# A change to a kernel

A Trainium2 kernel in raw Bass. Each change is traced through the code before it is run; then its result is given, and at the end why.

## The inputs

The reference program's inputs, by name, type and shape:

~~~text
L0_attn_x: float32 [16, 256, 128]
L0_attn_qkv_w: float32 [128, 384]
L0_attn_qkv_b: float32 [384]
L0_attn_out_w: float32 [128, 128]
L0_attn_out_b: float32 [128]
L0_attn_g_attn: float32 [128]
L0_attn_b_attn: float32 [128]
L0_attn_g1: float32 [128]
L0_attn_b1: float32 [128]
L0_attn_g2: float32 [128]
L0_attn_b2: float32 [128]
L0_attn_w_ctx: float32 [128, 128]
L0_attn_w_x: float32 [128, 128]
L0_attn_b_inl: float32 [128]
L0_attn_ff_w1: float32 [128, 512]
L0_attn_ff_b1: float32 [512]
L0_attn_ff_w2: float32 [512, 128]
L0_attn_ff_b2: float32 [128]
L0_ffn_up: float32 [8, 256, 128]
L0_ffn_gate: float32 [8, 256, 128]
L0_ffn_down: float32 [8, 128, 256]
L0_ffn_router: float32 [8, 128]
L0_ffn_w_up_s: float32 [256, 128]
L0_ffn_w_gate_s: float32 [256, 128]
L0_ffn_w_down_s: float32 [128, 256]
L0_c: float32 [16, 128]
L0_wmod: float32 [128, 768]
L1_attn_Wp: float32 [128, 40]
L1_attn_bp: float32 [40]
L1_attn_Wv: float32 [128, 128]
L1_attn_Wo: float32 [128, 128]
L1_ffn_router_w: float32 [128, 8]
L1_ffn_up_w: float32 [7, 128, 512]
L1_ffn_gate_w: float32 [7, 128, 512]
L1_ffn_down_w: float32 [7, 512, 128]
L1_ffn_shared_up_w: float32 [128, 512]
L1_ffn_shared_gate_w: float32 [128, 512]
L1_ffn_shared_down_w: float32 [512, 128]
L1_c: float32 [16, 128]
L1_wmod: float32 [128, 768]
~~~

## The kernel

This version passes the check below. Parts that the changes do not touch are left out, as marked.

~~~python
import concourse.bass as bass
from concourse import mybir
from contextlib import ExitStack
FP32 = mybir.dt.float32
BF16 = mybir.dt.bfloat16
ALU = mybir.AluOpType
ACT = mybir.ActivationFunctionType
AX_X = mybir.AxisListType.X
P = 128
BATCH, SEQ, D = 16, 256, 128
TOK = BATCH * SEQ
CH = 512
NCH = TOK // CH
BPC = CH // SEQ
# ... lines 15 to 18 left out
STEPS, DT = 8, 0.1
# ... lines 20 to 23 left out
TILES = TOK // P
# ... lines 25 to 27 left out
TURNED = D + 8
RING, OUTS = 12, 8
SQ = P // 32
def adaln_kernel(nc, a):
    ctx = ExitStack()
    with ctx:
# ... lines 34 to 37 left out
        X = sb("X", [P, TOK])
        H = sb("H", [P, TILES * TURNED])
        N = sb("N", [P, TOK])
        ATT = sb("ATT", [P, TOK])
        XS = sb("XS", [P, TOK])
# ... lines 43 to 45 left out
        center = sb("center", [P, P])
# ... lines 47 to 52 left out
        before = sb("before", [P, P])
# ... lines 54 to 71 left out
        vb = sb("vb", [P, 2, D])
        cT = sb("cT", [P, 2, BATCH])
        sc = sb("sc", [P, 2, BATCH])
        wmod = sb("wmod", [P, 2, 6 * D])
        mod = sb("mod", [P, 2, 6, BATCH])
        gsg = sb("gsg", [P, 4, BATCH])
        gab = sb("gab", [P, 4, BATCH])
        g1s = sb("g1s", [P, 2])
        wpv = sb("wpv", [P, HEADS1 * DEPTH + D])
        bp = sb("bp", [P, 2, HEADS1 * DEPTH])
        wo1 = sb("wo1", [P, 2, D])
        region = sb("region", [P, 2 * (E0 + 1) * HID0])
        VAW = 2 * HEADS0 * 32 + 32
        va1 = region[:, 0:8 * HEADS1 * 32].rearrange("p (a n h c) -> p a n h c", a=4, n=2, c=32)
        up0 = region[:, 0:(E0 + 1) * HID0].rearrange("p (e h) -> p e h", e=E0 + 1)
        gate0 = region[:, (E0 + 1) * HID0:].rearrange("p (e h) -> p e h", e=E0 + 1)
        down0 = sb("down0", [P, E0 + 1, HID0 // P, D])
        up1 = H[:, 0:(E1 + 1) * HID1].rearrange("p (e h) -> p e h", e=E1 + 1)
        gate1 = ATT[:, 0:(E1 + 1) * HID1].rearrange("p (e h) -> p e h", e=E1 + 1)
        down1 = XS[:, 0:(E1 + 1) * HID1].rearrange("p (e j d) -> p e j d", e=E1 + 1, d=D)
        turnw = sb("turnw", [P, 2, TURNED])
        sqb = sb("sqb", [P, 4, CH])
        rsb = sb("rsb", [P, 4, CH])
        xnb = sb("xnb", [P, 4, CH])
        qm = sb("qm", [P, 3, 4, SEQ])
        kf = sb("kf", [P, 3, SEQ])
# ... lines 98 to 103 stand in the diff
        qs = sb("qs", [P, 2, SEQ])
        av = [sqb[:, (b + 1) % 2, :] for b in range(BATCH)]
        rec, ao = rsb[:, 0, :], xnb[:, 0, :]
        lf, lw = qm[:, :, 0:2, :], qm[:, :, 2:4, :]
        av1, rec1, ao1 = sqb[:, 0:2, :], rsb[:, 0:2, :], xnb[:, 0, :]
        pw = sb("pw", [P, 2, 4, 3 * P])
        wgate, wup = [pw[:, :, :, :].rearrange("p w u t -> p (w u t)")[:, 2 * FF * n:2 * FF * (n + 1)]
                      .rearrange("p (b h) -> p b h", b=2) for n in range(2)]
        zb = sb("zb", [P, 2 * HEADS1 * DEPTH])
        ez = sb("ez", [P, 2 * HEADS1 * DEPTH])
        pq = sb("pq", [P, 2 * HEADS1, DEPTH, 2])
        levels = [None, None] + [sb(f"level{d}", [P, 2 * HEADS1, 2 ** d]) for d in range(2, DEPTH + 1)]
        def table(x, n):
            return x[:, n * 256:(n + 1) * 256].rearrange("p (t e) -> p t e", e=8)
        qm_flat = qm[:, :, :, :].rearrange("p a g t -> p (a g t)")
        pr_flat = pr[:, :]
        less, expl, cand, runs = [table(qm_flat, n) for n in range(4)]
        runs = runs.rearrange("p t e -> p (t e)").rearrange("p (e t) -> p e t", e=8)
        onehot = qm_flat[:, 1024:1152].bitcast(BF16).rearrange("p (t e) -> p t e", e=8)
        steps8 = pr_flat[:, 0:320]
        place = table(pr_flat, 2)
        small = sb("small", [P, 8, 40])
        pos = sb("pos", [P, TILES], mybir.dt.int32)
        eid = sb("eid", [P, 40], mybir.dt.int32)
        padded = sb("padded", [P, 16], mybir.dt.int32)
        slot_in = sb("slot_in", [P, RING, ROW])
        slot_out = xnb[:, 2:4, :].rearrange("p a (b d) -> p (a b) d", d=D)
        rows = [x[:, 0:TILES * TURNED].rearrange("p (t c) -> p t c", c=TURNED) for x in (H, region)]
        sorted_rows = [nc.dram_tensor(f"sorted_rows{l}", (SLOTS * P, ROW), FP32) for l in range(2)]
        token_rows = [nc.dram_tensor(f"token_rows{l}", (TOK + SLOTS * P, D), FP32) for l in range(2)]
        PS = ctx.enter_context(nc.psum_tensor("PS", [P, 8, CH], FP32))
# ... lines 135 to 139 left out
        credit = sem("credit")
        mod_silu, mod_ps, mod_step = sem("mod_silu"), sem("mod_ps"), sem("mod_step")
        ln_cen, ln_sq, ln_var, ln_lv, ln_rs, ln_xn, ln_out = [sem("ln_" + n) for n in ("cen", "sq", "var", "lv", "rs", "xn", "out")]
        a_qkps, a_k, a_q, a_vps, a_va = [sem("a_" + n) for n in ("qkps", "k", "q", "vps", "va")]
        a_s, a_mx, a_st, a_sp, a_mt, a_m = [sem("a_" + n) for n in ("s", "mx", "st", "sp", "mt", "m")]
        a_t, a_p, a_cut, a_av, a_cp, a_sh = [sem("a_" + n) for n in ("t", "p", "cut", "av", "cp", "sh")]
        a_moved = [sem(f"a_moved{n}") for n in range(2)]
        a_inv, a_on, a_pj, a_att, a_h = [sem("a_" + n) for n in ("inv", "on", "pj", "att", "h")]
        i_p, i_u, i_d, i_v, i_x, i_h, i_w = [sem("i_" + n) for n in ("p", "u", "d", "v", "x", "h", "w")]
        f_h, f_g, f_y, f_hy, f_x = [sem("f_" + n) for n in ("h", "g", "y", "hy", "x")]
        b_zv, b_z, b_va, b_ez, b_lv, b_lt, b_lf, b_w, b_lw, b_st = [
            sem("b_" + n) for n in ("zv", "z", "va", "ez", "lv", "logits", "lf", "w", "lw", "st")]
        b_s, b_p, b_cut, b_av, b_cp, b_sh, b_inv, b_on, b_pj, b_x = [
            sem("b_" + n) for n in ("s", "p", "cut", "av", "cp", "sh", "inv", "on", "pj", "x")]
        RS = [{n: sem(f"r{l}_{n}") for n in (
            "xt", "s_gate", "onehot", "counts", "step", "pos",
            "dispatched", "s_up", "s_silu", "s_hidden", "s_sum", "s_x",
            "back", "x")} for l in range(2)]
        slot_sems = {n: sem("r_" + n) for n in ("xt_even", "xt_odd", "eid", "xk", "xf", "gate", "up", "wgate", "wup", "silu", "hidden", "down", "y")}
        r_load, r_sent = [sem(f"r_load{n}") for n in range(RING)], [sem(f"r_sent{n}") for n in range(RING)]
        for l in range(2):
            RS[l].update(slot_sems, load=r_load, sent=r_sent)
        chunk_in = [sem(f"chunk_in{n}") for n in range(NCH)]
        r_fill, r_fix = sem("r_fill"), sem("r_fix")
        st_out = sem("st_out")
        va_ones, wo_zero = sem("va_ones"), sem("wo_zero")
# ... lines 166 to 172 stand in the diff
        TURNS = [range(3 * h, min(3 * h + 3, TILES)) for h in range(-(-TILES // 3))]
        TAKEN = [len(TURNS[n::2]) for n in range(2)]
        A_PST, A_PSO, A_PSM = 3, 6, 7
        A_UNITS = 8 * BATCH
        A_LAG = 11
        A_CUT = 160
        A_STEPS = 8 * (BATCH + 2)
        F_H, F_Y = 6, 7
        def u_bank(q):
            return 4 + (q % 4 if q < 4 * STEPS else q % 2)
        NORM_STEPS = {8 * (b + 3) + (5 if b < BATCH - 3 else 2) if b < BATCH - 2 else 8 * (b + 2) + 6: b for b in range(BATCH)}
        OUT_STEPS = {8 * (b + 3) + 7 if b < BATCH - 3 else 8 * (b + 3) + 3 if b < BATCH - 2 else 8 * (b + 2) + 7: b
                     for b in range(BATCH)}
        SPREAD_BY_DMA = BATCH - 2
        SPREAD_STEPS = {8 * (b + 2) + 5: b for b in range(SPREAD_BY_DMA, BATCH)}
        LOG_STEPS = {8 * (b + 3) if b < BATCH - 2 else 8 * (b + 2) + 5: b for b in range(BATCH)}
        EXP_STEPS = {8 * (b + 3) + (2 if b < BATCH - 3 else 0) if b < BATCH - 2 else 8 * (b + 2) + 5: b for b in range(BATCH)}
        RESIDUAL_STEPS = {8 * (b + 4) + 2 if b < BATCH - 3 else 8 * (b + 3) + (5 if b < BATCH - 2 else 1): b
                          for b in range(BATCH - 1)}
        B_PSO, B_PSX = 6, 7
        ZV = HEADS1 * DEPTH + D
        LN_EXP = "natural_log_exp_and_others"
        LN_MODA0, LN_ATTN, LN_G1, LN_G2, LN_MODB0, LN_MODA1, LN_MODB1 = range(7)
        LNO = 4
        LD_A, LD_M0 = (7 + HEADS0) * 16, 12 * 16
        LD_L1 = (4 + HEADS1) * 16
        MOE = [dict(l=0, E=E0, NH=HID0 // P, HID=HID0, up=up0, gate=gate0, down=down0, cap=E0 - 1, ln=LN_MODB0),
               dict(l=1, E=E1, NH=HID1 // P, HID=HID1, up=up1, gate=gate1, down=down1, cap=E1 - 1, ln=LN_MODB1)]
# ... lines 201 to 206 left out
        def _(sp):
            def tokens(k):
                s = slice(k * CH, (k + 1) * CH)
                sp.dma_start(X[:, s], a["xT"][:, s]).then_inc(chunk_in[k], 16)
            sp.dma_start(center[:, :], a["center"]).then_inc(ld_s, 16)
# ... lines 212 to 220 left out
            for dst, src in ((wqkv, a["wqkv"]), (vb, a["vb"]), (qmask, a["qmask"]),
                             (ident, a["ident"]), (identb, a["identb"]), (maskqk, a["maskqk"]),
                             (maskkq, a["maskkq"])):
                sp.dma_start(dst[...], src).then_inc(ld_a, 16)
# ... lines 225 to 228 left out
            for dst, src in ((wctx, a["wctx"]), (wx, a["wx"]), (w1, a["w1"]), (w2, a["w2"]), (b1c, a["b1c"])):
                sp.dma_start(dst[...], src).then_inc(ld_b, 16)
            for dst, src in ((down0, a["down0"]), (turnw[:, 0, 0:D], a["ident"]), (turnw[:, 0, D:], a["rw0"]),
                             (rank, a["rank"]), (before, a["before"]), (ones, a["ones"]), (upto, a["upto"]),
                             (tile_starts, a["tile_starts"]), (tile_ids, a["tile_ids"]), (token_ids, a["token_ids"])):
                sp.dma_start(dst[...], src).then_inc(ld_m0, 16)
            for dst, src in ((wpv[:, 0:HEADS1 * DEPTH], a["wp"]), (wpv[:, HEADS1 * DEPTH:], a["wv1"]), (bp[:, :, :], a["bp"]),
                             (prefix[:, :], a["prefix"])):
                sp.dma_start(dst, src).then_inc(ld_l1, 16)
# ... lines 238 to 253 left out
            for dst, src in ((up0, a["up0"]), (gate0, a["gate0"])):
                sp.dma_start(dst, src).then_inc(ld_m0, 16)
            sp.wait_ge(i_h, NCH)
            for dst, src in ((gate1, a["gate1"]), (down1, a["down1"])):
                sp.dma_start(dst, src).then_inc(ld_m1, 16)
# ... lines 259 to 261 left out
                for k in range(SLOTS_AT[l]):
                    r = k % RING
                    if k >= RING:
                        sp.wait_ge(q["xk"], l * SLOTS + k - RING + 1)
                        sp.wait_ge(q["y"], l * SLOTS + k - RING + 1)
                        sp.wait_ge(q["sent"][r], of_slot(l, k - RING))
                    sp.dma_start(slot_in[:, r, :], sorted_rows[l][k * P:(k + 1) * P, :]).then_inc(q["load"][r], 16)
            def returned(l):
                q = RS[l]
                sp.wait_ge(q["s_x"], NCH - 1)
                for r in range(RING):
                    sp.wait_ge(q["sent"][r], 16 * sum(n[r] for n in LOADS_AT[:l + 1]))
                for n in range(NCH):
                    if n == NCH - 1:
                        sp.wait_ge(q["s_up"], NCH * MOE[l]["NH"])
                    sp.dma_start(N[:, n * CH:(n + 1) * CH].rearrange("p (n d) -> p n d", d=D),
                                 token_rows[l][n * CH:(n + 1) * CH, :].rearrange("(n p) d -> p n d", p=P)
                                 ).then_inc(chunk_in[n], 16)
            tiles(0)
            sp.dma_start(up1, a["up1"]).then_inc(ld_m1, 16)
            returned(0)
            tiles(1)
            returned(1)
            for t in range(NCH):
                sp.wait_ge(RS[1]["x"], t + 1)
                sp.dma_start(a["out"][:, t * CH:(t + 1) * CH], X[:, t * CH:(t + 1) * CH]).then_inc(st_out, 16)
# ... lines 288 to 300 stand in the diff
                    t = 8 * call + k
                    pe.wait_ge(ln_sq, t + 1)
                    pe.wait_ge(ln_lv, t + 3 - len(at[1]))
                    nc.tensor.matmul(PS[:, at[1][k % len(at[1])], :], meanm[:, :], sqb[:, k % 4, :],
                                     start=True, stop=True).then_inc(ln_var, 1)
                    if k + 2 < last:
                        centre(k + 2)
                    if between:
                        between(k)
            def modulation(l):
                pe.wait_ge(ld_c[l], 32)
                pe.wait_ge(mod_silu, 4)
                for m in range(6):
                    c = (l * 6 + m) * BATCH
                    last = nc.tensor.matmul(PS[:, 7, c:c + BATCH], wmod[:, l, m * D:(m + 1) * D], sc[:, l, :],
                                            start=True, stop=True)
                last.then_inc(mod_ps, 1)
            pe.wait_ge(ld_s, 32)
            pe.wait_ge(credit, 2)
            ln(LN_MODA0, X, lambda k: pe.wait_ge(chunk_in[k], 16),
               lambda k: modulation(0) if k == 0 else modulation(1) if k == 6 else None)
            def idle(n, bank, width=CH):
                for _ in range(n):
                    nc.tensor.matmul(PS[:, bank, 0:width], center[:, :], wmod[:, 0, 0:width], start=True, stop=True)
            def project_qk(b):
                if b:
# ... lines 327 to 335 left out
            ln(LN_ATTN, H, lambda k: pe.wait_ge(ln_out, LNO + k + 1), first_batch)
            def project_v(b):
                if b >= 4:
                    pe.wait_ge(a_att, 2 * (b - 3))
                elif b:
# ... lines 341 to 347 left out
            def out_columns(first, last):
                for c in range(2):
                    m = nc.tensor.matmul(PS[:, A_PSM, SEQ + first:SEQ + last], wout[:, c, :], ao[:, c * SEQ + first:c * SEQ + last],
# ... lines 351 to 363 left out
            def out_project(b):
# ... lines 365 to 367 left out
                elif b == BATCH - 4:
# ... lines 369 to 372 left out
            def row_scores(t, n, low):
# ... lines 374 to 379 left out
                else:
                    if t < 2:
                        pe.wait_ge(ln_xn, 8 * LN_ATTN + 10 + t)
# ... lines 383 to 385 left out
            def minus_maxima(v):
                b, g, pair = v // 8, v % 8 // 2, (2 * (v % 2), 2 * (v % 2) + 1)
                if v == 0:
                    pe.wait_ge(mod_step, 11)
                    pe.wait_ge(ln_xn, 8 * LN_ATTN + 12)
# ... lines 391 to 450 left out
                    idle(3, 0)
                if u == 1 and 1 <= b <= BATCH:
                    transpose_maxima(b - 1)
                if u == 3 and b < BATCH:
                    project_v(b)
                if u == 5 and b + 1 < BATCH:
                    project_qk(b + 1)
                if t in OUT_STEPS:
                    out_project(OUT_STEPS[t])
            idle(1, 0)
            pe.wait_ge(a_h, BATCH)
            ln(LN_G1, H)
            pe.wait_ge(ld_b, 80)
            pe.wait_ge(i_w, 1)
            def pull(q):
                half, n, k = q // (4 * STEPS), q // 4 % STEPS, q % 4
                s = slice((4 * half + k) * CH, (4 * half + k + 1) * CH)
                if n == 0:
                    if half:
                        pe.wait_ge(i_u, q - 3)
                    else:
                        pe.wait_ge(ln_out, LNO + 8 * LN_G1 + k + 1)
                        pe.wait_ge(ln_xn, 8 * LN_G1 + k + 9)
                    nc.tensor.matmul(PS[:, k, :], wctx[:, :], ATT[:, s], start=True, stop=False)
                    nc.tensor.matmul(PS[:, k, :], wxs[:, :], XS[:, s], start=False, stop=True).then_inc(i_p, 1)
                else:
# ... lines 477 to 485 stand in the diff
                    pe.wait_ge(ln_out, LNO + 8 * LN_G2 + t + 1)
                if j:
                    pe.wait_ge(f_g, j + 4)
                else:
                    pe.wait_ge(ln_xn, 8 * LN_G2 + 8)
                nc.tensor.matmul(PS[:, F_H, :], w1[:, j % 4 * P:(j % 4 + 1) * P], N[:, t * CH:(t + 1) * CH],
                                 start=True, stop=True).then_inc(f_h, 1)
            def narrow(j):
                if j % 4 == 0:
                    pe.wait_ge(f_hy, j // 4 + 2)
                pe.wait_ge(f_g, j + 5)
                m = nc.tensor.matmul(PS[:, F_Y, :], w2[:, j % 4, :], sqb[:, j % 4, :], start=(j % 4 == 0), stop=(j % 4 == 3),
                                     skip_group_check=True)
# ... lines 499 to 509 stand in the diff
                pe.wait_ge(ln_out, LNO + 8 * LN_G2 + t + 1)
                for j in range(FF // P):
                    if t == NCH // 2:
                        pe.wait_ge(ln_xn, 8 * LN_G2 + 9 + j)
                    pe.wait_ge(f_g, 4 * t + j + 1)
                    nc.tensor.matmul(PS[:, j, :], w1[:, j * P:(j + 1) * P], N[:, t * CH:(t + 1) * CH],
                                     start=True, stop=True).then_inc(f_h, 1)
                pe.wait_ge(f_hy, t + 1)
                for j in range(FF // P):
                    pe.wait_ge(f_g, 4 * t + j + 5)
                    last = nc.tensor.matmul(PS[:, 4 + t % 2, :], w2[:, j, :], sqb[:, j, :],
                                            start=(j == 0), stop=(j == FF // P - 1))
                last.then_inc(f_y, 1)
            def moe(c):
                E, NH, HID, l = c["E"], c["NH"], c["HID"], c["l"]
                up, gate, down, q = c["up"], c["gate"], c["down"], RS[c["l"]]
                down_f = (down[:, :, :, :] if l == 0 else down).rearrange("p e j d -> p (e j d)")
                def route(k):
                    pe.wait_ge(ln_out, LNO + 8 * c["ln"] + k + 1)
                    for h in turned_by(k):
                        if h >= 3:
                            pe.wait_ge(q["xt_even" if h % 2 else "xt_odd"], l * TAKEN[(h - 3) % 2] + (h - 3) // 2 + 1)
                        for i, t in enumerate(TURNS[h]):
                            m = nc.tensor.matmul(PS[:, XT[h % 3], i * TURNED:(i + 1) * TURNED], N[:, t * P:(t + 1) * P],
                                                 turnw[:, l, :], start=True, stop=True)
                        m.then_inc(q["xt"], 1)
                ln(c["ln"], X, c["ready_pe"], lambda k: route(k - 3) if k >= 3 else None, at=LN_AT3)
                for k in range(NCH - 3, NCH):
                    route(k)
                def shared_in(j):
                    x = N[:, j // NH * CH:(j // NH + 1) * CH]
# ... lines 541 to 624 left out
            def turn_back(l, k):
# ... lines 626 to 629 left out
                for n in range(4):
                    m = nc.tensor.transpose(PS[:, 6 + k % 2, n * P:(n + 1) * P], N[:, k * CH + n * P:k * CH + (n + 1) * P],
# ... lines 632 to 644 left out
            ln(LN_MODA1, X, residual_ready)
            pe.wait_ge(ld_l1, LD_L1)
            pe.wait_ge(va_ones, 7)
            def project_zv(b):
# ... lines 649 to 653 left out
                for n in range(2):
                    last = nc.tensor.matmul(PS[:, 4, n * ZV:(n + 1) * ZV], N[:, b * SEQ + n * P:b * SEQ + (n + 1) * P], wpv[:, :],
                                            start=True, stop=True)
                last.then_inc(b_zv, 1)
            def transpose_leaves(b):
# ... lines 659 to 661 left out
                for g in range(2):
                    for n in range(2):
                        h = n * HEADS1 + 4 * g
                        last = nc.tensor.transpose(PS[:, 5, g * SEQ + n * P:g * SEQ + (n + 1) * P],
                                                   levels[DEPTH][:, h:h + 4, :].rearrange("p h l -> p (h l)"), ident[:, :])
                last.then_inc(b_lt, 1)
# ... lines 668 to 686 left out
            def weigh_wave(b, g):
# ... lines 688 to 694 left out
                for k in range(2):
                    for u in range(4):
                        last = nc.tensor.matmul(PS[32 * u:32 * u + 32, B_PSO, c + P * k:c + SEQ],
# ... lines 698 to 700 left out
                last.then_inc(b_av, 1)
            def out_project1(b):
# ... lines 703 to 705 left out
                for g in range(2):
                    last = nc.tensor.matmul(PS[:, B_PSX, 0:SEQ], wo1[:, g, :], ao1[:, g * SEQ:(g + 1) * SEQ],
                                            start=(g == 0), stop=(g == 1))
                last.then_inc(b_pj, 1)
# ... lines 710 to 739 left out
        def _(act):
# ... lines 741 to 748 left out
            def ln(call, between=None, at=LN_AT, late=False, first=0, last=NCH, ahead=None):
                def square(k):
                    act.wait_ge(ln_cen, 8 * call + k + 1)
                    nc.scalar.activation(sqb[:, k % 4, :], PS[:, at[0][k % len(at[0])], :], ACT.Square).then_inc(ln_sq, 1)
                square(first)
                square(first + 1)
                if ahead:
                    ahead()
                for k in range(first, last):
                    t = 8 * call + k
                    act.wait_ge(ln_var, t + 1)
                    nc.scalar.activation(rsb[:, k % 4, :], PS[:, at[1][k % len(at[1])], :], ACT.Ln, bias=EPS).then_inc(ln_lv, 1)
                    if k + 2 < last and not late:
                        square(k + 2)
                    act.wait_ge(ln_lv, t + 3)
                    nc.scalar.activation(rsb[:, k % 4, :], rsb[:, k % 4, :], ACT.Exp, scale=-0.5).then_inc(ln_rs, 1)
                    if k + 2 < last and late:
                        square(k + 2)
                    if between:
                        between(k)
            nc.scalar.preload_act_table_set(LN_EXP)
            ln(LN_MODA0, ahead=exp_c)
# ... lines 771 to 778 left out
            ln(LN_ATTN, lambda k: take_qk(0) if k == 5 else None)
# ... lines 780 to 809 left out
            def add_bias(b, first, last):
                return nc.scalar.activation(ATT[:, b * SEQ + first:b * SEQ + last], PS[:, A_PSM, SEQ + first:SEQ + last],
                                            ACT.Identity, bias=col(C_OUTB))
            for t in range(A_STEPS):
                b, u, v = t // 8, t % 8, t - A_LAG
                if 0 <= v < A_UNITS:
                    exps(v)
                if u == 1 and 1 <= b <= BATCH:
                    copy_maxima(b - 1)
                if t in LOG_STEPS:
                    log_sums(LOG_STEPS[t])
                if t in EXP_STEPS:
                    exp_sums(EXP_STEPS[t])
                if u == 4 and b >= 2:
                    keep_weighed(b - 2)
                if u == 5 and b + 1 < BATCH:
                    take_qk(b + 1)
                if t in OUT_STEPS:
                    act.wait_ge(a_pj, OUT_STEPS[t] + 1)
                    if OUT_STEPS[t] < BATCH - 3:
                        add_bias(OUT_STEPS[t], 0, A_CUT).then_inc(a_att, 1)
                    else:
                        add_bias(OUT_STEPS[t], 0, SEQ).then_inc(a_att, 2)
            ln(LN_G1)
            def bend(q):
                act.wait_ge(i_p, q + 1)
                if 4 <= q < 4 * STEPS:
                    act.wait_ge(i_v, q - 3)
# ... lines 838 to 844 stand in the diff
                if j % 4 == 0:
                    act.wait_ge(f_y, j // 4 + 1)
                nc.scalar.activation(sqb[:, j % 4, :], PS[:, bank, :], ACT.Gelu, bias=b1c[:, j % 4:j % 4 + 1]).then_inc(f_g, 1)
            for q in range(4 * STEPS):
                bend(q)
            nc.scalar.preload_act_table_set(LN_EXP)
            ln(LN_G2, at=LN_AT_U, last=NCH // 2)
            nc.scalar.preload_act_table_set("gelu_and_others")
            for j in range(2 * STEPS):
                bend(4 * STEPS + 2 * j)
                gelu(j, F_H)
                bend(4 * STEPS + 2 * j + 1)
            nc.scalar.preload_act_table_set(LN_EXP)
            act.wait_ge(f_y, NCH // 2 + 1)
            ln(LN_G2, first=NCH // 2)
            for j in range(2 * NCH, 4 * NCH):
                gelu(j, j % 4)
            def moe(c):
                NH, HID, l, q = c["NH"], c["HID"], c["l"], RS[c["l"]]
                def keep_rows(k):
                    for h in turned_by(k):
                        if h % 2:
                            act.wait_ge(q["xt"], h + 1)
                            t, n = TURNS[h][0], len(TURNS[h])
                            nc.scalar.activation(rows[l][:, t:t + n, :],
                                                 PS[:, XT[h % 3], 0:n * TURNED].rearrange("p (n d) -> p n d", d=TURNED),
                                                 ACT.Copy).then_inc(q["xt_odd"], 1)
                ln(c["ln"], lambda k: keep_rows(k - 4) if k >= 4 else None, at=LN_AT3, late=True)
# ... lines 873 to 919 left out
            ln(LN_MODA1, late=True)
# ... lines 921 to 960 left out
        def _(dve):
            nc.vector.sem_inc(ln_xn, 4)
# ... lines 963 to 968 left out
            def silu_c():
# ... lines 970 to 975 left out
                nc.vector.tensor_tensor(sc[:, :, :], sc[:, :, :], cT[:, :, :], ALU.mult).then_inc(mod_silu, 1)
            def modulate(l):
# ... lines 978 to 982 left out
                for n, m in ((0, 2), (1, 5)):
                    nc.vector.tensor_scalar(gsg[:, 2 * l + n, :], mod[:, l, m, :], 0.0, 2.0, ALU.is_ge, ALU.mult)
                    nc.vector.scalar_tensor_tensor(out=gab[:, 2 * l + n, :], in0=mod[:, l, m, :], scalar=-1.0,
                                                   in1=mod[:, l, m, :], op0=ALU.mult, op1=ALU.max)
                for m in (1, 4):
                    last = nc.vector.tensor_scalar(mod[:, l, m, :], mod[:, l, m, :], 1.0, None, ALU.add)
                last.then_inc(mod_step, 1)
# ... lines 990 to 994 left out
                nc.vector.tensor_tensor(gab[:, g, :], gsg[:, g, :], gab[:, g, :], ALU.mult).then_inc(mod_step, 1)
                dve.wait_ge(mod_step, steps + 4)
            def ln(call, dst, scale, shift, ahead=None, between=None, at=LN_AT, first=0, last=NCH, settle=True):
                def settle_chunk(k):
                    dve.wait_ge(ln_xn, 8 * call + k + 5)
                    if scale.shape[1] == 1:
                        m = nc.vector.tensor_scalar(dst[:, k * CH:(k + 1) * CH], xnb[:, k % 4, :], scale, shift,
                                                    ALU.mult, ALU.add)
                    else:
                        for b in range(BPC):
                            n = k * BPC + b
                            m = nc.vector.tensor_scalar(dst[:, n * SEQ:(n + 1) * SEQ], xnb[:, k % 4, b * SEQ:(b + 1) * SEQ],
                                                        scale[:, n:n + 1], shift[:, n:n + 1], ALU.mult, ALU.add)
                    m.then_inc(ln_out, 1)
                for k in range(first, last):
                    t = 8 * call + k
                    if ahead:
                        ahead(k)
                    dve.wait_ge(ln_rs, t + 1)
                    dve.wait_ge(ln_out, t + 1)
                    nc.vector.tensor_tensor(xnb[:, k % 4, :], PS[:, at[0][k % len(at[0])], :], rsb[:, k % 4, :],
                                            ALU.mult).then_inc(ln_xn, 1)
                    if k > first and settle:
                        settle_chunk(k - 1)
                    if between:
                        between(k)
                if settle:
                    settle_chunk(last - 1)
            silu_c()
            ln(LN_MODA0, H, mod[:, 0, 1, :], mod[:, 0, 0, :], ahead=lambda k: modulate(0) if k == 1 else None)
# ... lines 1025 to 1028 left out
            nc.vector.tensor_scalar(selb[:, :, :], qmask[:, :].rearrange("p (g o) -> p g o", o=1).to_broadcast([P, 4, P]),
                                    0.0, -1.0, ALU.is_gt, ALU.mult).then_inc(mod_step, 1)
            ln(LN_ATTN, N, col(C_GA), col(C_BA))
            def maxima(t):
# ... lines 1033 to 1035 left out
                for n in range(2):
# ... lines 1037 to 1040 left out
                    nc.vector.tensor_tensor_reduce(x[:, 0:SEQ], x[:, 0:SEQ], above[:, :], 1.0, -3e38, ALU.add, ALU.max,
                                                   mxs[:, t // 8 % 2, 1, j, g, 0:1])
                    nc.vector.tensor_tensor_reduce(x[:, SEQ:SEQ + P], x[:, SEQ:SEQ + P], above[:, P:SEQ], 1.0, -3e38,
                                                   ALU.add, ALU.max, mxs[:, t // 8 % 2, 0, j, g, 0:1]).then_inc(a_mx, 1)
            def upper(b, s):
                return high[:, b % 2, :, :].rearrange("p n (j g s) -> p n j g s", j=4, s=HD0)[:, :, :, :, s]
            def split_maxima(b):
                dve.wait_ge(a_mx, 16 * b + 16)
                nc.vector.tensor_tensor(mxs[:, b % 2, :, :, :, 1], mxs[:, b % 2, :, :, :, 0], upper(b, 0),
                                        ALU.subtract).then_inc(a_st, 1)
            def last_part(b):
                dve.wait_ge(a_st, b + 1)
                nc.vector.tensor_tensor(mxs[:, b % 2, :, :, :, 2], mxs[:, b % 2, :, :, :, 1], upper(b, 1),
# ... lines 1054 to 1064 left out
                if b:
                    dve.wait_ge(a_on, b)
                nc.vector.stream_shuffle(rec[:, :], av[b], [16 + p % 16 for p in range(32)]).then_inc(a_sh, 1)
            def normalise(b):
                dve.wait_ge(a_inv, 2 * b + 2)
                if 1 <= b < BATCH - 2:
                    dve.wait_ge(a_mt, b + 3)
                elif b:
                    dve.wait_ge(a_pj, b)
                nc.vector.tensor_tensor(ao[:, :], av[b], rec[:, :], ALU.mult).then_inc(a_on, 1)
            dve.wait_ge(va_ones, 6)
            dve.wait_ge(mod_step, 10)
            for t in range(A_STEPS):
                b, u = t // 8, t % 8
                if t in SPREAD_STEPS:
                    spread_sums(SPREAD_STEPS[t])
                if u == 4 and b < BATCH:
                    values(b)
                if t < A_UNITS:
                    maxima(t)
                if t == A_UNITS:
                    last_part(BATCH - 1)
                if t in NORM_STEPS:
                    normalise(NORM_STEPS[t])
                if u == 7 and b < BATCH:
                    split_maxima(b)
# ... lines 1091 to 1096 stand in the diff
                return q // (4 * STEPS), q // 4 % STEPS, q % 4
            def drive(q):
                half, n, k = step_of(q)
                s = slice((4 * half + k) * CH, (4 * half + k + 1) * CH)
                dve.wait_ge(i_u, q + 1)
                if n:
                    dve.wait_ge(i_x, q - 3)
                m = nc.vector.scalar_tensor_tensor(out=PS[:, u_bank(q), :] if n else V[:, s], in0=XS[:, s], scalar=-DT * DT,
                                                   in1=PS[:, u_bank(q), :], op0=ALU.mult, op1=ALU.add)
                m.then_inc(i_d if n else i_v, 1)
            def velocity(q):
                half, n, k = step_of(q)
                s = slice((4 * half + k) * CH, (4 * half + k + 1) * CH)
                if n:
                    dve.wait_ge(i_d, half * 4 * (STEPS - 1) + 4 * (n - 1) + k + 1)
                    nc.vector.scalar_tensor_tensor(out=V[:, s], in0=V[:, s], scalar=1.0 - DT, in1=PS[:, u_bank(q), :],
                                                   op0=ALU.mult, op1=ALU.add).then_inc(i_v, 1)
            def settle(c):
                s = slice(c * CH, (c + 1) * CH)
                dve.wait_ge(i_x, c // 4 * 4 * STEPS + 4 * (STEPS - 1) + c % 4 + 1)
                nc.vector.scalar_tensor_tensor(out=H[:, s], in0=XS[:, s], scalar=DT * DT, in1=H[:, s],
                                               op0=ALU.mult, op1=ALU.add).then_inc(i_h, 1)
            def feed(t, bank):
                s = slice(t * CH, (t + 1) * CH)
                dve.wait_ge(f_y, t + 2)
                nc.vector.scalar_tensor_tensor(out=H[:, s], in0=PS[:, bank, :], scalar=col(C_FB2), in1=H[:, s],
                                               op0=ALU.add, op1=ALU.add).then_inc(f_hy, 1)
                dve.wait_ge(f_hy, t + 3)
                for n in range(t * BPC, (t + 1) * BPC):
                    s = slice(n * SEQ, (n + 1) * SEQ)
                    last = nc.vector.scalar_tensor_tensor(out=X[:, s], in0=H[:, s], scalar=gab[:, 0, n:n + 1], in1=X[:, s],
                                                          op0=ALU.mult, op1=ALU.add)
                last.then_inc(f_x, 1)
            for q in range(4 * STEPS):
# ... lines 1131 to 1139 stand in the diff
                if q > 4 * STEPS:
                    velocity(q - 1)
# ... lines 1142 to 1147 stand in the diff
            velocity(STEPS * NCH - 1)
            for c in range(NCH // 2 + 2, NCH):
                settle(c)
            feed(NCH // 2 - 1, F_Y)
            ln(LN_G2, N, col(C_G2), col(C_B2), first=NCH // 2)
            for t in range(NCH // 2, NCH):
                feed(t, 4 + t % 2)
            def gated(l, n, ps):
                return nc.vector.scalar_tensor_tensor(out=X[:, n * SEQ:(n + 1) * SEQ], in0=ps,
                                                      scalar=gab[:, 2 * l + 1, n:n + 1], in1=X[:, n * SEQ:(n + 1) * SEQ],
                                                      op0=ALU.mult, op1=ALU.add)
            def moe(c):
                E, NH, HID, l, q = c["E"], c["NH"], c["HID"], c["l"], RS[c["l"]]
                def keep_rows(k):
                    for h in turned_by(k):
                        if h % 2 == 0:
                            dve.wait_ge(q["xt"], h + 1)
                            t, n = TURNS[h][0], len(TURNS[h])
                            nc.vector.tensor_copy(rows[l][:, t:t + n, :],
                                                  PS[:, XT[h % 3], 0:n * TURNED].rearrange("p (n d) -> p n d", d=TURNED)
                                                  ).then_inc(q["xt_even"], 1)
                ln(c["ln"], N, mod[:, l, 4, :], mod[:, l, 3, :],
                   between=lambda k: keep_rows(k - 4) if k >= 4 else None, at=LN_AT3)
                for k in range(NCH - 4, NCH):
                    keep_rows(k)
                dve.wait_ge(q["xt_even"], (l + 1) * TAKEN[0])
# ... lines 1174 to 1176 left out
                def shared_next(n):
                    for j in range(todo[0], min(todo[0] + n, NCH * NH)):
                        dve.wait_ge(q["s_silu"], j + 3)
                        dve.wait_ge(q["s_up"], j + 1)
                        nc.vector.tensor_tensor(rsb[:, j % 2, :], sqb[:, j % 2, :], PS[:, 2 + j % 2, :],
                                                ALU.mult).then_inc(q["s_hidden"], 1)
# ... lines 1183 to 1204 left out
                link(nc.vector.scalar_tensor_tensor(out=cand, in0=less, scalar=0.0,
                                                    in1=over(rank[:, :].rearrange("p (o e) -> p o e", o=1), T8),
                                                    op0=ALU.is_equal, op1=ALU.mult))
# ... lines 1208 to 1210 left out
                if l:
# ... lines 1212 to 1214 left out
                    link(nc.vector.tensor_scalar(weight, onehot[:, :, 7], -ALPHA, ALPHA, ALU.mult, ALU.add))
                    link(nc.vector.tensor_tensor(rows[l][:, :, D + 1], weight, invert, ALU.mult))
# ... lines 1217 to 1225 left out
                link(nc.vector.tensor_tensor_scan(runs_flat, keep[:, :, :].rearrange("p e t -> p (e t)"), PS[:, 7, 0:256], 0.0, ALU.mult, ALU.add))
# ... lines 1227 to 1231 left out
                link(nc.vector.tensor_tensor_scan(ends, keep[:, 0, 1:9], starts, 0.0, ALU.mult, ALU.add))
# ... lines 1233 to 1237 left out
                link(nc.vector.tensor_tensor(place, place, onehot, ALU.mult))
# ... lines 1239 to 1246 left out
                nc.vector.tensor_scalar(eid[:, :], small[:, 0, :], float(c["cap"]), float(HID), ALU.min,
                                        ALU.mult).then_inc(q["eid"], 1)
# ... lines 1249 to 1251 left out
                def gate_hidden(k):
# ... lines 1253 to 1257 left out
                    nc.vector.tensor_tensor(rsb[:, b, 0:HID], sqb[:, b, 0:HID], PS[:, 2 + b, 0:HID],
                                            ALU.mult).then_inc(q["hidden"], 1)
# ... lines 1260 to 1299 left out
            ln(LN_MODA1, N, mod[:, 1, 1, :], mod[:, 1, 0, :], settle=False,
# ... lines 1301 to 1310 left out
            def leaves(b):
# ... lines 1312 to 1318 left out
                nc.vector.tensor_scalar(pq[:, :, :, 1:2], pq[:, :, :, 0:1], -1.0, 1.0, ALU.mult, ALU.add).then_inc(b_st, 1)
                for d in range(2, DEPTH + 1):
# ... lines 1321 to 1324 left out
                    last = nc.vector.tensor_tensor(levels[d][:, :, :].rearrange("p h (m o) -> p h m o", o=2),
                                                   up.to_broadcast([P, 2 * HEADS1, m, 2]),
                                                   step.to_broadcast([P, 2 * HEADS1, m, 2]), ALU.mult)
                    last.then_inc(b_lv if d == DEPTH else b_st, 1)
# ... lines 1329 to 1336 left out
            def normalise1(b):
# ... lines 1338 to 1340 left out
                nc.vector.tensor_tensor(ao1[:, :], av1[:, b % 2, :], rec1[:, b % 2, :], ALU.mult).then_inc(b_on, 1)
            def residual1(b):
                dve.wait_ge(b_pj, b + 1)
                s = slice(b * SEQ, (b + 1) * SEQ)
                nc.vector.scalar_tensor_tensor(out=X[:, s], in0=PS[:, B_PSX, 0:SEQ], scalar=gab[:, 2, b:b + 1],
                                               in1=X[:, s], op0=ALU.mult, op1=ALU.add).then_inc(b_x, 1)
# ... lines 1347 to 1376 left out
        def _(pool):
# ... lines 1378 to 1385 left out
            def mask_queries(b, g):
# ... lines 1387 to 1389 left out
                nc.gpsimd.tensor_scalar(qm[:, b % 3, g, :], qs[:, b % 2, :], qmask[:, g:g + 1], None, ALU.mult).then_inc(a_q, 1)
            def residual(b):
                pool.wait_ge(a_att, 2 * (b + 1))
                s = slice(b * SEQ, (b + 1) * SEQ)
                nc.gpsimd.tensor_tensor(H[:, s], H[:, s], ATT[:, s], ALU.add).then_inc(a_h, 1)
# ... lines 1395 to 1405 left out
            nc.gpsimd.memset(mxs[:, :, :, :, :, :].rearrange("p c n j g s -> p (c n j g s)"), 0.0).then_inc(va_ones, 1)
# ... lines 1407 to 1425 left out
            for q in range(STEPS * NCH):
                c = 4 * (q // (4 * STEPS)) + q % 4
                s = slice(c * CH, (c + 1) * CH)
                pool.wait_ge(i_v, q + 1)
                nc.gpsimd.tensor_tensor(XS[:, s], XS[:, s], V[:, s], ALU.add).then_inc(i_x, 1)
# ... lines 1431 to 1450 left out
            for n in range(BATCH):
                pool.wait_ge(ln_xn, 8 * LN_MODA1 + n // BPC + 5)
                m = nc.gpsimd.tensor_scalar(N[:, n * SEQ:(n + 1) * SEQ], xnb[:, n // BPC % 4, n % BPC * SEQ:(n % BPC + 1) * SEQ],
                                            mod[:, 1, 1, n:n + 1], mod[:, 1, 0, n:n + 1], ALU.mult, ALU.add)
# ... lines 1455 to 1459 left out
def kernel(**inputs):
# ... lines 1461 to 1475 left out
    arr["center"] = (np.eye(D) - 1.0 / D).astype(f)
# ... lines 1477 to 1530 left out
~~~

## The check

Each version is built for the chip and then run in the instruction-level simulator with its race detector on. The run must end, and the outputs must be finite and agree with the reference within bounds. A version can fail by a data race, a semaphore race, a deadlock, NaN or inf, wrong values, a read of memory that it has not written, or a refusal by the build. The simulator fills memory that was never written with NaN and refuses most reads of bytes that still belong to an earlier tile. The race detector takes semaphore waits and drains, with what follows from them, as order. Queue order serves between TensorE's matmuls and transposes, except in the row-tile case below; on another engine it does not order a compute instruction's write after an earlier compute instruction's read, whatever the distance. It also counts as data races, when nothing orders them, two engines on one PSUM bank and 32-partition quadrant, reads included; two matmuls from different row tiles of one tiling mode into one bank and quadrant; and two Pool instructions in which different Q7 cores both read or both write the same 16 partitions, the cores being counted from each operand's start partition. A wait on an engine's compute instruction covers its earlier compute instructions. Most reads of SBUF or PSUM bytes last written under another tensor's name are refused, padding included.

## Change 1, to the kernel above

~~~diff
--- before.py
+++ after.py
@@ -98,6 +98,7 @@
         selb = sb("selb", [P, 4, P], BF16)
         mxs = sb("mxs", [P, 2, 2, 4, 4, HD0])
         high = mxs[:, :, :, :, :, :].rearrange("p c n j g s -> p (c n j g s)").bitcast(BF16)
+        center_u = mxs[:, :, :, :, :, :].rearrange("p c n j g s -> p (c n j g s)")[:, 0:P]
         high = high.rearrange("p (c n k h) -> p c n k h", c=2, n=2, h=2)[:, :, :, :, 1]
         mrow = sb("mrow", [P, 2, 3 * P], BF16)
         pr = sb("pr", [P, 6 * P])
@@ -166,7 +167,8 @@
         block = ctx.enter_context(nc.Block())
         LN_AT = (0, 1, 2, 3), (4, 5)
         LN_AT3 = (0, 1, 2), (4, 5)
-        LN_AT_U = (6, 7, 4), (5,)
+        LN_AT_U = (4, 5, 6, 2), (7, 3)
+        JOINED = 3
         LATE_AT = (2, 3)
         AHEAD = 4
         XT = (3, 6, 7)
@@ -288,13 +290,18 @@
             sp.wait_ge(st_out, 16 * NCH)
         @block.tensor
         def _(pe):
-            def ln(call, src, ready=None, between=None, at=LN_AT, first=0, last=NCH):
+            def ln(call, src, ready=None, between=None, at=LN_AT, first=0, last=NCH, joined=0):
                 def centre(k):
                     if ready:
                         ready(k)
                     pe.wait_ge(ln_xn, 8 * call + k + 5 - len(at[0]))
-                    nc.tensor.matmul(PS[:, at[0][k % len(at[0])], :], center[:, :], src[:, k * CH:(k + 1) * CH],
-                                     start=True, stop=True).then_inc(ln_cen, 1)
+                    m = nc.tensor.matmul(PS[:, at[0][k % len(at[0])], :], center[:, :], src[:, k * CH:(k + 1) * CH],
+                                         start=True, stop=(k >= joined))
+                    if k < joined:
+                        pe.wait_ge(i_x, 4 * (STEPS - 1) + k + 1)
+                        m = nc.tensor.matmul(PS[:, at[0][k % len(at[0])], :], center_u[:, :], XS[:, k * CH:(k + 1) * CH],
+                                             start=False, stop=True)
+                    m.then_inc(ln_cen, 1)
                 centre(first)
                 centre(first + 1)
                 for k in range(first, last):
@@ -477,9 +484,17 @@
                     pe.wait_ge(i_v, q - 3)
                     nc.tensor.matmul(PS[:, k, :], wxs[:, :], V[:, s], start=False, stop=True,
                                      skip_group_check=True).then_inc(i_p, 1)
-            for q in range(4 * STEPS + 4):
+            for q in range(4 * STEPS):
                 pull(q)
-            ln(LN_G2, H, lambda k: pe.wait_ge(i_h, k + 1), at=LN_AT_U, last=NCH // 2)
+            def state_done(k):
+                if k == 0:
+                    pe.wait_ge(i_v, 4 * (STEPS - 1) + 1)
+                elif k < JOINED:
+                    pe.wait_ge(i_v, 4 * STEPS)
+                else:
+                    pe.wait_ge(i_h, 1)
+            pe.wait_ge(i_w, 3)
+            ln(LN_G2, H, state_done, at=LN_AT_U, last=NCH // 2, joined=JOINED)
             def widen(j):
                 t = j // 4
                 if j % 4 == 0:
@@ -499,11 +514,9 @@
                 if j % 4 == 3:
                     m.then_inc(f_y, 1)
             for j in range(2 * STEPS):
-                if j >= 2:
-                    pull(4 * STEPS + 2 * j)
+                pull(4 * STEPS + 2 * j)
                 widen(j)
-                if j >= 2:
-                    pull(4 * STEPS + 2 * j + 1)
+                pull(4 * STEPS + 2 * j + 1)
                 narrow(j)
             ln(LN_G2, H, lambda k: pe.wait_ge(i_h, k + 1), first=NCH // 2)
             for t in range(NCH // 2, NCH):
@@ -838,7 +851,7 @@
                 elif q >= 4 * STEPS + 2:
                     act.wait_ge(i_v, q - 1)
                 elif q == 4 * STEPS:
-                    act.wait_ge(ln_xn, 8 * LN_G2 + 7)
+                    act.wait_ge(ln_xn, 8 * LN_G2 + 6)
                 nc.scalar.activation(PS[:, u_bank(q), :], PS[:, q % 4, :], ACT.Tanh, bias=col(C_INL)).then_inc(i_u, 1)
             def gelu(j, bank):
                 act.wait_ge(f_h, j + 1)
@@ -1091,6 +1104,7 @@
             dve.wait_ge(ld_b, 80)
             nc.vector.tensor_scalar(wxs[:, :], wx[:, :], DT * DT, None, ALU.mult).then_inc(i_w, 1)
             nc.vector.tensor_scalar(g1s[:, :], cols[:, C_G1:C_B1 + 1], 1.0 / (DT * DT), None, ALU.mult).then_inc(i_w, 1)
+            nc.vector.tensor_scalar(center_u[:, :], center[:, :], DT * DT, None, ALU.mult).then_inc(i_w, 1)
             dve.wait_ge(i_w, 2)
             ln(LN_G1, XS, g1s[:, 0:1], g1s[:, 1:2])
             def step_of(q):
@@ -1131,9 +1145,8 @@
                 drive(q)
                 if q:
                     velocity(q - 1)
-            settle(0)
             velocity(4 * STEPS - 1)
-            for c in range(1, NCH // 2):
+            for c in range(JOINED, NCH // 2):
                 settle(c)
             ln(LN_G2, N, col(C_G2), col(C_B2), at=LN_AT_U, last=NCH // 2)
             for q in range(4 * STEPS, STEPS * NCH):
@@ -1142,6 +1155,8 @@
                 if q == STEPS * NCH - 1:
                     settle(NCH // 2)
                 drive(q)
+                if q < 4 * STEPS + JOINED:
+                    settle(q - 4 * STEPS)
                 if q % 8 == 0 and q >= 4 * STEPS + 8:
                     feed(q // 8 - STEPS // 2 - 1, F_Y)
             settle(NCH // 2 + 1)
~~~

### Trace

1. Hunks in order.
   - `center_u`: a new fp32 view of the first 128 columns of `mxs`.
   - `LN_AT_U` becomes centre banks (4,5,6,2) and variance banks (7,3). `JOINED = 3`.
   - PE `ln`: for k < `joined`, a second matmul `center_u` × XS accumulates onto `center` × H, after a wait on `i_x`.
   - PE: pulls 32..35 move from before `ln(LN_G2)` into the widen/narrow loop. `state_done` replaces the `i_h` wait, and `i_w >= 3` is added.
   - ACT `bend(32)`: its `ln_xn` threshold drops from +7 to +6.
   - DVE: writes `center_u` (third `i_w`). `settle(0..2)` move behind `drive(32..34)`. Only `settle(3)` stays before the LN.

2. Arithmetic. `settle` makes H = DT²·XS + H. For chunks 0..2, PE forms center·H + (DT²·center)·XS, which is the same centred value. `center` is eye − 1/D, symmetric, so its use as stationary operand is right, and both operands are fp32. Flags: `stop=(k >= joined)` is False for k = 0..2, then `start=False, stop=True` closes the group. With default `joined=0`, the other calls keep `start=True, stop=True`.

3. Is the view large enough? `mxs` holds 2·2·4·4·HD0 = 64·HD0 words, and the code uses part index 2, so HD0 ≥ 3 and there are at least 192 words. The slice 0:128 fits. It carries the tensor name `mxs`, so writer and reader share a name.

4. Does writing `center_u` race with attention's use of `mxs`? Its last reader should be `transpose_maxima(15)`, on PE at t = 8·16+1 = 129; its body is left out. On DVE, `normalise(15)` runs at t = 8·17+6 = 142 and takes `dve.wait_ge(a_pj, b)` with b = 15. The 15th `a_pj` comes from `out_project(14)` at t = 8·16+7 = 135, after 129 on PE. PE's transposes follow DVE's `maxima`, `split_maxima` and `last_part` through the `a_*` chain. That wait therefore covers the reads and the earlier DVE accesses. The source `center` reached PE under `ld_s >= 32`, and DVE follows PE through the LN results.

5. `i_w` counts wxs 1, g1s 2, `center_u` 3, all from DVE in queue order. PE takes `i_w >= 1` before the pulls and `i_w >= 3` before the LN, so the first `center_u` read comes after its write. DVE's own `i_w >= 2` still covers g1s.

6. Centre banks against first-half work.
   - `u_bank(28..31)` = 4,5,6,7; `pull` and `bend` use banks 0..3.
   - `i_v` reaches 4 from `drive(0..3)`, then one per `velocity`, so `velocity(28)` makes it 29.
   - `centre(0)` writes bank 4 after `i_v >= 29`, hence after the last read of u in bank 4.
   - `centre(1)` (bank 5) waits `i_v >= 32`, after `velocity(31)`, which follows `drive(31)` and its `i_u >= 32`. All 32 bends and reads of banks 4..7 are then finished.
   - `centre(2)` (bank 6), variance 0 (bank 7), variance 1 (bank 3) and `centre(3)` (bank 2) follow on PE, so they inherit that order.

7. Is XS final? For k = 0,1,2 PE waits `i_x >= 29,30,31`, which are Pool's q = 28,29,30, the last updates of those chunks. Chunk 3 waits `i_h >= 1`; the first `i_h` is now `settle(3)`, which itself waits `i_x >= 32`. The thresholds match the new order.

8. LN counters. LN_G2 is call 3, and `ln_xn` starts at 4, so it stands at 28 before the call. `centre(k)` waits 24+k+1 ≤ 28, harmless because four banks serve four chunks. The variance wait is `ln_lv >= t+1` with an initial surplus of 2: 25 and 26 pass at once, and k = 2 needs 27, the Ln of k = 0 that frees bank 7. For k = 3, 28 frees bank 3.

9. Can pulls 34 and 35 overwrite banks 2 and 3 while LN still reads them? `pull(34)` itself waits only `i_u >= 31`. The PE order is pull 32, widen 0, pull 33, narrow 0, pull 34. `widen(0)` contains `pe.wait_ge(ln_xn, 8 * LN_G2 + 8)`, which is 32, so all four xn are done. That covers DVE's read of bank 2 and, through `ln_rs`, ACT's reads of banks 3 and 7. Pulls 32 and 33 touch banks 0 and 1, which LN does not use, and `i_u >= 29, 30` covers the bends there.

10. `bend(32)` writes bank 4 and `bend(33)` writes bank 5. `ln_xn >= 30` means xn(0) and xn(1) are done, the readers of exactly those banks. `widen(0)` writes bank 6 after xn(2), and `narrow(0)` writes bank 7 later still. The lowered threshold is exact.

11. Moved settles. `settle(0)` overwrites H chunk 0, which PE read in `centre(0)`. DVE's LN waits `ln_rs`, which follows `ln_var` and `ln_cen`, so the read is finished. `feed(0)` reads that H at q = 40. In between, `velocity(36)` waits `i_d` for `drive(36)`, a DVE instruction issued after settles 0..2; the wait covers them. Queue order alone is not needed.

12. `i_h` order is settle(3), 0, 1, 2, 4, 5, 6, 7. The second PE LN asks k+1 = 5 for chunk 4, and `settle(4)` is the fifth. SP's `i_h >= NCH` still means all eight, so loads into ATT and XS remain behind every settle.

13. Deadlock? PE `centre(0..2)` needs only first-half `i_v` and `i_x`. `settle(3)` needs Pool's q = 31, fed by `velocity(31)`. After LN, `pull(32)` enables `bend(32)`; `widen(0)` enables `gelu(0)`; `pull(33)` precedes `narrow(0)`, which needs that gelu. `bend(34)` needs `i_v >= 33`, from `drive(32)`, which needs only `bend(32)`. `pull(36)` also needs `i_v >= 33`. At the last trip, j = 15 issues pulls 62 and 63, so each pull occurs once. No wait points backwards.

14. Weighing: no fault was followed to failure. The riskiest new accesses are the pull into LN's banks 2 and 3, closed by `pe.wait_ge(ln_xn, 8 * LN_G2 + 8)`, and the reuse of `mxs`, closed by the `a_pj` wait in `normalise(15)`. Left-out uses of `mxs` leave a little doubt. The forecast is that the version should pass.

Verdict before the run: it passes the check (chance of passing: 88 in 100).

### Result

The version passed the check. It also gave the right result on a Trainium2 chip.

## Why change 1 passed

A near version failed with a data race:

~~~text
PsumBankConflict: PSUM bank conflict (core 0): PE WRITE(PS) and the earlier DVE READ(PS) both use PSUM bank 7, partitions 0-31, and nothing orders them: the earlier instruction is DVE instruction #1235 and engine PE is only synchronized with DVE instructions through #1232.
[cut]
~~~

From that version to this one:

~~~diff
--- before.py
+++ after.py
@@ -488,6 +488,8 @@
                 pull(q)
             def state_done(k):
-                if k < JOINED:
-                    pe.wait_ge(i_v, 4 * (STEPS - 1) + k + 1)
+                if k == 0:
+                    pe.wait_ge(i_v, 4 * (STEPS - 1) + 1)
+                elif k < JOINED:
+                    pe.wait_ge(i_v, 4 * STEPS)
                 else:
                     pe.wait_ge(i_h, 1)
~~~

The riskiest spot is the first variance matmul of the first `ln(LN_G2, ...)` call on PE. With `LN_AT_U = (4, 5, 6, 2), (7, 3)` it writes bank 7, which is also `u_bank(31)`; `drive(31)` and `velocity(31)` both read that bank. On PE it comes straight after `centre(0)` and `centre(1)`, before `centre(2)`.

What orders it is `pe.wait_ge(i_v, 4 * STEPS)` in `centre(1)`. `drive(0..3)` give four increments and `velocity(4..31)` give 28, so 32 means that `velocity(31)` is done. A wait on it covers the earlier DVE instructions, `drive(31)` included.

In the near version `centre(1)` waited only for `4 * (STEPS - 1) + k + 1` = 30, that is `velocity(29)`, and the matching `i_x >= 30` adds nothing later. `drive(31)`, `velocity(30)` and `velocity(31)` were still open. The message agrees: PE writes bank 7 after a DVE read, synchronized only through #1232 while the read is #1235. The read is `velocity(31)`: with `velocity(29)` as #1232, `drive(31)`, `velocity(30)` and `velocity(31)` are #1233 to #1235.

The deciding rule, from the PSUM page and the message, is that two engines on one bank and quadrant need an order. The page says the hardware does not arbitrate such a collision; the near version on the chip is not run.

The trace in hindsight. The forecast was right. Step 6 decided it: it lists bank 7 as variance 0 and derives from `i_v >= 32` that all reads of banks 4 to 7 are finished, the very order that the near version lacked. Recounted: `velocity(28)` gives 29, `ln_xn` stands at 28 before the call, `widen(0)` waits for 32, `bend(32)` for 30, and the last pulls are 62 and 63.

Step 14 named other accesses as riskiest, though step 6 had closed the one that matters. Step 4 rested partly on left-out bodies for the last use of `mxs`; the pass settles that doubt for the simulator.

To carry over. When a norm's PSUM banks are moved onto banks that another loop has just used, check the wait ahead of each write, the variance banks included: a wait per chunk can free that chunk's centre bank and still leave the variance bank in use.
